# A change to a kernel

A Trainium2 kernel in raw Bass. Each change is traced through the code before it is run; then its result is given, and at the end why.

## The inputs

From the reference program:

~~~python
kernel_name = 'mk_xattn_ffn_d1_seqx_r4_a1f975'
~~~

The reference program's inputs, by name, type and shape:

~~~text
x: float32 [4, 512, 512]
ctx_1024: float32 [4, 512, 256]
L0_xattn_Wq: float32 [512, 512]
L0_xattn_bq: float32 [512]
L0_xattn_Wk: float32 [256, 512]
L0_xattn_bk: float32 [512]
L0_xattn_Wv: float32 [256, 512]
L0_xattn_bv: float32 [512]
L0_xattn_Wkv_dca: float32 [256, 1024]
L0_xattn_bkv_dca: float32 [1024]
L0_xattn_qn_w: float32 [32]
L0_xattn_qn_b: float32 [32]
L0_xattn_kn_w: float32 [32]
L0_xattn_kn_b: float32 [32]
L0_xattn_kn_dca_w: float32 [32]
L0_xattn_kn_dca_b: float32 [32]
L0_xattn_Wo: float32 [512, 512]
L0_xattn_bo: float32 [512]
L0_ffn_gate_w: float32 [64, 512]
L0_ffn_w_gate: float32 [64, 352, 512]
L0_ffn_w_up: float32 [64, 352, 512]
L0_ffn_w_down: float32 [64, 512, 352]
L0_ffn_sh_gate: float32 [704, 512]
L0_ffn_sh_up: float32 [704, 512]
L0_ffn_sh_down: float32 [512, 704]
~~~

## The kernel

This version passes the check below. Parts that the changes do not touch are left out, as marked.

~~~python
from contextlib import ExitStack
import concourse.bass as bass
from concourse import mybir
ALU = mybir.AluOpType
ACT = mybir.ActivationFunctionType
F32 = mybir.dt.float32
F32R = mybir.dt.float32r
I32 = mybir.dt.int32
AX = mybir.AxisListType.X
P = 128
NB, S, D = 4, 512, 512
DY = 256
H, HD = 16, 32
DCA = 16
MAIN = S - DCA
T = S // P
# ... lines 17 to 22 stand in the diff
FCH = [(0, 128), (128, 128), (256, 96)]
SHARED = FS // F
NO_ROW = float(1 << 20)
SC = HD ** -0.5
class Signal:
    def __init__(self, sem, per, first=0):
        self.sem, self.per, self.first = sem, per, first
    def value(self, turn, n):
# ... lines 31 to 37 stand in the diff
        def sem(name):
            return ctx.enter_context(nc.semaphore(name))
        def sig(name, per, first=0):
            return Signal(sem(name), per, first)
        ps = ctx.enter_context(nc.psum_tensor("ps_a", [P, 8, 512], F32))
# ... lines 43 to 51 left out
        prob = sb("prob", [P, 2, T, S])
# ... lines 53 to 57 left out
        wg = sb("wg", [P, DC, E])
# ... lines 59 to 66 stand in the diff
        rstd = sb("rstd", [P, 4])
        ss = sb("ss", [P, 2, T, H])
# ... lines 69 to 95 stand in the diff
        wd_lo = qs[:, 4:8, :].rearrange("p h n -> p (h n)").rearrange("p (c n) -> p c n", c=YC)
        cd = kt[:, 0, 0:YC * NB * DCA].rearrange("p (c n) -> p c n", c=YC)
        bd = kt[:, 1:3, :].rearrange("p t n -> p (t n)")
        cd_hi = qs[:, 8, 0:YC * NB * DCA].rearrange("p (c n) -> p c n", c=YC)
        cd_lo = qs[:, 9, 0:YC * NB * DCA].rearrange("p (c n) -> p c n", c=YC)
# ... lines 101 to 107 left out
        ND = NB * DCA
        with nc.Block() as block:
            @block.sync
            def _(sp):
# ... lines 112 to 133 left out
                sp.dma_start(table.rearrange("(p n) c -> p (n c)", p=P),
                             xh[:, 3, 0:2 * E * CB]).then_inc(tab_out, 16)
                sp.wait_ge(dve_pre, 3)
                sp.dma_start(kvd, kvd_rows[0:ND, :]).then_inc(kvd_out, 16)
                sp.wait_ge(kvd_out, 16)
                sp.wait_ge(tab_out, 16)
# ... lines 140 to 147 stand in the diff
                pool.memset(v_last[:], 0.0)
# ... lines 149 to 164 stand in the diff
                                   fill=1.0, base=-97, pattern=[[0, DCA]], channel_multiplier=1)
                pool.affine_select(out=v_last[:, :, 0, HD:HD + 1], in_=v_last[:, :, 0, HD:HD + 1],
                                   compare_op=ALU.is_ge, fill=1.0, base=-(P - DCA), pattern=[[0, H]],
                                   channel_multiplier=1)
                pool.affine_select(out=v_last[:, :, 1, HD:HD + 1], in_=v_last[:, :, 1, HD:HD + 1],
                                   compare_op=ALU.is_gt, fill=1.0, base=P - DCA, pattern=[[0, H]],
                                   channel_multiplier=-1)
# ... lines 172 to 215 left out
            def _(act):
                act.wait_ge(consts_done, 2)
                act.wait_ge(pe_pre, 1)
                for h in range(H):
                    act.activation(ks[96:128, h, :], kt[96:128, 3, :], ACT.Copy)
                act.drain().then_inc(act_pre, 1)
            @block.tensor
            def _(pe):
                pe.wait_ge(dve_pre, 2)
                for c in range(2):
                    passes = [(a, w, y) for a, w in ((cd_hi, wd_hi), (cd_hi, wd_lo), (cd_lo, wd_hi))
                              for y in range(YC)]
                    for i, (a, w, y) in enumerate(passes):
                        last = pe.matmul(ps[0:ND, c, :], a[:, y, :], w[:, y, c * D:(c + 1) * D],
                                         start=i == 0, stop=i == len(passes) - 1)
                last.then_inc(pe_pre, 1)
# ... lines 232 to 239 left out
        ctx_hi, ctx_lo = sig("ctx_hi", 1), sig("ctx_lo", 1, first=1)
# ... lines 241 to 244 left out
        ss_ready = sig("ss_ready", 2 * T, first=1)
        hstd_ready = sig("hstd_ready", 2)
        qk_norm = sig("qk_norm", 2 * T)
        qk_done = sig("qk_done", 2 * T, first=1)
        hi3_ready = sig("hi3_ready", 2 * T, first=1)
        lo3_ready = sig("lo3_ready", 2 * T, first=1)
# ... lines 251 to 259 left out
        pv_ready = sig("pv_ready", H, first=1)
# ... lines 261 to 263 left out
        att_ready = sig("att_ready", T, first=1)
# ... lines 265 to 281 stand in the diff
        HI_LO = lambda a_hi, a_lo, b_hi, b_lo: ((a_hi, b_hi), (a_hi, b_lo), (a_lo, b_hi))
        PROJ, TRB, STB, POB = 4, 6, 4, 7
# ... lines 284 to 289 stand in the diff
                    sp.dma_start(cT, ins["ctxT"][bass.ds(b, 1)].rearrange("a (c p) n -> p (a c) n", p=P)).then_inc(ctx_in.sem, 16)
                    sp.wait_ge(qk_done.sem, qk_done.value(b, 0))
                    sp.dma_start(kt[P - DCA:P, T - 1, :], kvd[bass.ds(b * DCA, DCA), 0:D]).then_inc(kd_in.sem, 16)
                    sp.wait_ge(pv_ready.sem, pv_ready.value(b, 0))
                    sp.dma_start(v_last[P - DCA:P, :, 1, 0:HD],
                                          kvd[bass.ds(b * DCA, DCA), D:2 * D].rearrange("p (h d) -> p h d", d=HD)).then_inc(vd_in.sem, 16)
                    sp.wait_ge(x1_ready.sem, x1_ready.value(b, T))
# ... lines 297 to 304 stand in the diff
                give_first(pool, "gpsimd")
                with pool.Fori(0, NB) as b:
                    pool.wait_ge(xh_ready.sem, xh_ready.value(b, T))
                    pool.tensor_tensor(x[:], x[:], bc(bo[:].unsqueeze(1), [P, T, D]), ALU.add).then_inc(xb_ready.sem, 1)
                    for u in range(2 * T):
# ... lines 310 to 315 left out
                        pool.tensor_tensor(v, v, bc(lnw[:, i + 1, :].unsqueeze(1), [P, H, HD]), ALU.add).then_inc(qk_done.sem, 1)
                    for h in range(H):
                        pool.wait_ge(pv_taken.sem, pv_taken.value(b, h + 1))
                        if h == 0:
                            pool.wait_ge(lo3_ready.sem, lo3_ready.value(b, T))
# ... lines 321 to 336 stand in the diff
                    dve.bn_stats(bst[:, t, :], x[:, t, :])
# ... lines 338 to 345 left out
            def _(dve):
                give_first(dve, "vector")
                with dve.Fori(0, NB) as b:
# ... lines 349 to 421 left out
                    def residual(t):
                        dve.wait_ge(att_ready.sem, att_ready.value(b, t + 1))
                        dve.tensor_tensor(x[:, t, :], ps[:, PROJ + t % 2, :], x[:, t, :], ALU.add).then_inc(x1_ready.sem, 1)
                        dve.drain()
                    layer_stats(dve, b, residual, 1)
                    for t in range(T):
# ... lines 428 to 497 stand in the diff
# ... lines 498 to 501 left out
            @block.scalar
            def _(act):
                give_first(act, "scalar")
                with act.Fori(0, NB) as b:
# ... lines 506 to 515 left out
                    for half, src in ((0, xh), (1, kt)):
                        for t in range(T):
                            u = half * T + t
                            act.wait_ge(qk_raw.sem, qk_raw.value(b, u + 1))
                            if u >= 2:
# ... lines 521 to 526 stand in the diff
                    for u in range(2 * T):
                        src = xh if u < T else kt
                        act.wait_ge(qk_done.sem, qk_done.value(b, u + 1))
# ... lines 530 to 540 left out
                    for h in range(H):
                        act.wait_ge(nmT_ready.sem, nmT_ready.value(b, h + 1))
                        act.activation(qs[96:128, h, :], ps[0:32, TRB, :], ACT.Copy).then_inc(nmT_in.sem, 1)
                        for c in range(T):
# ... lines 545 to 547 left out
                            act.activation(prob[:, h % 2, c, :], ps[:, STB + c % 2, :], ACT.Exp).then_inc(prob_ready.sem, 1)
# ... lines 549 to 552 left out
                    act.activation(std[:], mv[:, :, 1], ACT.Sqrt, bias=eps5[:]).then_inc(std_ready.sem, 1)
# ... lines 554 to 564 stand in the diff
                    for c in range(DC):
                        for t in range(T):
                            if c == 0:
                                ready(t)
                            last = pe.transpose(ps[:, c, t * P:(t + 1) * P], of[:, t, c * P:(c + 1) * P], ident[:])
                        last.then_inc(tr_ready.sem, 1)
                def product(dst, m, t, pairs, chunks, done):
                    steps = [(l, r, c) for l, r in pairs for c in range(chunks)]
                    for i, (l, r, c) in enumerate(steps):
                        last = pe.matmul(dst, l[:, c, t * P:t * P + m], r[:, c, :],
                                         start=i == 0, stop=i == len(steps) - 1)
                    last.then_inc(done.sem, 1)
                give_first(pe, "tensor")
# ... lines 578 to 585 stand in the diff
                        if u == 0:
                            pe.wait_ge(lo_ready.sem, lo_ready.value(b, DC))
                        if u == T:
                            pe.wait_ge(ctx_lo.sem, ctx_lo.value(b, 1))
# ... lines 590 to 667 left out
                    for t in range(T):
                        for c in range(DC):
# ... lines 670 to 714 stand in the diff
    def __add__(self, n):
        return Item(self.pair, self.q + n, self.items)
# ... lines 717 to 730 left out
class NetworkBuffers:
    def __init__(self, nc, ctx):
        def sb(name, shape, dt=F32):
            return ctx.enter_context(nc.sbuf_tensor(name, shape, dt))
        nb = 2
        self.ps = ctx.enter_context(nc.psum_tensor("ps_c", [P, 8, 512], F32))
# ... lines 737 to 745 left out
        self.ids_g, self.ids_s = sb("ids_g", [P, 2, nb], I32), sb("ids_s", [P, 2, nb], I32)
        self.wsl = sb("wsl", [P, 2, nb])
        self.ident = sb("ident_c", [P, P])
        self.slots = sb("slots", [P, E * CB, 2])
        self.ids = sb("ids", [P, E * CB], I32)
# ... lines 751 to 757 stand in the diff
    sets = 3
    XT0, GU0, Y0 = 0, 2, 5
    def sem(what):
        return ctx.enter_context(nc.semaphore(f"{name}_{what}"))
    def sig(what, per):
        return Signal(sem(what), per)
# ... lines 764 to 780 left out
    passed = sem("passed")
# ... lines 782 to 826 left out
    def scatter(pool, it):
# ... lines 828 to 836 left out
        for k in range(nb):
            pool.indirect_dma_start(
                out=out, out_offset=bass.IndirectOffsetOnAxis(B.ids_s[:, p, k:k + 1], 0),
                in_=B.y[:, p, k, :], in_offset=None, bounds_check=N - 1, oob_is_err=False,
                compute_op=ALU.add).then_inc(added.sem, 16)
    def pool_program(pool):
        def before(it):
            gather(pool, it)
            gather(pool, it + 1)
# ... lines 846 to 851 stand in the diff
        drive(pool, before, slot, after)
    HALVES = [(0, 0), (1, 1)]
    def cut_gu(eng, it, half, act):
# ... lines 855 to 1031 left out
    return dict(sync=sync_program, gpsimd=pool_program, scalar=scalar_program,
                vector=vector_program, tensor=tensor_program)
def third_blocks(nc, ctx, B, over, w_gu, w_d, hbuf, out):
    ps = B.ps
    XT, GU0, Y0 = 0, 1, 4
    p = 0
    def sig(what, per, first=0):
        return Signal(ctx.enter_context(nc.semaphore(f"third_{what}")), per, first)
# ... lines 1040 to 1046 left out
    gu_lo = sig("gu_lo", 2)
    gu_ready, sg_ready = sig("gu_ready", NF), sig("sg_ready", NF)
    h_ready, h_hi, h_lo = sig("h_ready", NF), sig("h_hi", NF), sig("h_lo", NF)
    y_ready, y_taken = sig("y_ready", 1), sig("y_taken", 1)
    passed = ctx.enter_context(nc.semaphore("third_passed"))
    xt = [t[:, p, :, 0:P] for t in (B.xt_hi, B.xt_lo)]
    xt_bank = ps[:, XT, :].rearrange("p (c n) -> p c n", c=DC)
    gate = [ps[0:m, GU0 + c, 0:P] for c, (_, m) in enumerate(FCH)]
    up = [ps[0:m, GU0 + c, P:2 * P] for c, (_, m) in enumerate(FCH)]
    sg, h = ([t[0:m, c % 2, (c // 2) * P:(c // 2 + 1) * P] for c, (_, m) in enumerate(FCH)] for t in (B.sg, B.h))
    hh, hl = ([t[0:m, p, c, 0:P] for c, (_, m) in enumerate(FCH)] for t in (B.h_hi, B.h_lo))
    D_PARTS = [(slice(0, P), slice(0, 2)), (slice(0, FCH[2][1]), slice(2, 3))]
# ... lines 1059 to 1067 stand in the diff
        sp.sem_inc(w_cut.sem, 1)
        def body(j):
            e = expert(sp, j)
            sp.wait_ge(w_cut.sem, w_cut.value(j, 0))
            sp.dma_start(B.raw_gu[:, p].rearrange("p a n -> p (a n)"), w_gu(e)).then_inc(w_in.sem, 16)
            src = w_d(e)
            sp.dma_start(B.raw_d[:, p, 0:2, :], src[0:2 * P, :].rearrange("(c p) n -> p c n", p=P)).then_inc(w_in.sem, 16)
            sp.dma_start(B.raw_d[0:FCH[2][1], p, 2, :], src[2 * P:F, :]).then_inc(w_in.sem, 16)
        each(sp, body)
    def gpsimd(pool):
        def body(j):
            e = expert(pool, j)
# ... lines 1080 to 1097 left out
        def body(j):
            act.wait_ge(w_in.sem, w_in.value(j, 48))
            for half in range(2):
                raw = B.raw_gu[:, p, half].rearrange("p (c f) -> p c f", c=DC)
                act.activation(B.gu_hi[:, p, half], raw, ACT.Copy).then_inc(w_hi.sem, 1)
            act.wait_ge(xt_ready.sem, xt_ready.value(j, 1))
            act.activation(xt[0], xt_bank, ACT.Copy).then_inc(xt_hi.sem, 1)
            act.activation(B.d_hi[0:P, p, 0:2], B.raw_d[0:P, p, 0:2], ACT.Copy)
            act.activation(B.d_hi[0:96, p, 2], B.raw_d[0:96, p, 2], ACT.Copy).then_inc(w_hi.sem, 1)
            for c in range(NF):
                act.wait_ge(gu_ready.sem, gu_ready.value(j, c + 1))
                act.activation(sg[c], gate[c], ACT.Silu).then_inc(sg_ready.sem, 1)
                act.wait_ge(h_ready.sem, h_ready.value(j, c + 1))
                act.activation(hh[c], h[c], ACT.Copy).then_inc(h_hi.sem, 1)
            act.wait_ge(y_ready.sem, y_ready.value(j, 1))
            act.activation(B.y[:, p, 0, :], ps[:, Y0, :], ACT.Copy, scale=B.wsl[:, p, 0:1]).then_inc(y_taken.sem, 1)
        each(act, body)
    def vector(dve):
        def body(j):
            for half in range(2):
                raw = B.raw_gu[:, p, half].rearrange("p (c f) -> p c f", c=DC)
                dve.wait_ge(w_hi.sem, w_hi.value(j, half + 1))
                dve.tensor_tensor(B.gu_lo[:, p, half], raw, B.gu_hi[:, p, half].bitcast(F32),
                                  ALU.subtract).then_inc(gu_lo.sem, 1)
            dve.wait_ge(xt_hi.sem, xt_hi.value(j, 1))
            dve.tensor_tensor(xt[1], xt_bank, xt[0].bitcast(F32), ALU.subtract).then_inc(xt_lo.sem, 1)
            dve.wait_ge(w_hi.sem, w_hi.value(j, 3))
            dve.tensor_tensor(B.d_lo[:, p, 0:2], B.raw_d[:, p, 0:2], B.d_hi[:, p, 0:2].bitcast(F32), ALU.subtract)
            dve.tensor_tensor(B.d_lo[0:96, p, 2], B.raw_d[0:96, p, 2], B.d_hi[0:96, p, 2].bitcast(F32),
                              ALU.subtract).then_inc(w_cut.sem, 1)
            for c in range(NF):
                dve.wait_ge(sg_ready.sem, sg_ready.value(j, c + 1))
                dve.tensor_tensor(h[c], sg[c], up[c], ALU.mult).then_inc(h_ready.sem, 1)
                dve.wait_ge(h_hi.sem, h_hi.value(j, c + 1))
                dve.tensor_tensor(hl[c], h[c], hh[c].bitcast(F32), ALU.subtract).then_inc(h_lo.sem, 1)
        each(dve, body)
    def tensor(pe):
        def body(j):
# ... lines 1136 to 1141 left out
            for c, (o, m) in enumerate(FCH):
                for half, dst in enumerate((gate[c], up[c])):
                    steps = [(w, x, d) for w, x in ((B.gu_hi, xt[0]), (B.gu_hi, xt[1]), (B.gu_lo, xt[0]))
                             for d in range(DC)]
                    for i, (w, x, d) in enumerate(steps):
                        last = pe.matmul(dst, w[:, p, half, d, o:o + m], x[:, d, :],
# ... lines 1148 to 1152 left out
            for i, (a, w, c) in enumerate(steps):
                last = pe.matmul(ps[:, Y0, :], a[c], w[0:FCH[c][1], p, c, :], start=i == 0, stop=i == len(steps) - 1)
# ... lines 1155 to 1172 stand in the diff
                pool.memset(B.xg[:], 0.0)
                pool.memset(B.sh_w[:], 1.0)
                pool.iota(B.sh_ids[:], [[0, SHARED], [P, 2 * blocks]], base=0, channel_multiplier=1)
# ... lines 1176 to 1226 stand in the diff
           L0_ffn_w_up, L0_ffn_w_down, L0_ffn_sh_gate, L0_ffn_sh_up, L0_ffn_sh_down):
# ... lines 1228 to 1244 left out
        w_gu=gate_up(np.asarray(L0_ffn_w_gate), np.asarray(L0_ffn_w_up)),
        w_d=c(np.asarray(L0_ffn_w_down).transpose(0, 2, 1)),
        sh_gu=gate_up(np.asarray(L0_ffn_sh_gate).reshape(SHARED, F, D), np.asarray(L0_ffn_sh_up).reshape(SHARED, F, D)),
        sh_d=c(np.asarray(L0_ffn_sh_down).T.reshape(SHARED, F, D)))
    nc = bacc.Bacc("TRN2", target_bir_lowering=False, num_devices=1)
    ins = {k: nc.dram_tensor(f"in_{k}", a.shape, mybir.dt.from_np(a.dtype), kind="ExternalInput").ap()
           for k, a in arrays.items()}
# ... lines 1252 to 1255 left out
~~~

## The check

Each version is built for the chip and then run in the instruction-level simulator with its race detector on. The run must end, and the outputs must be finite and agree with the reference within bounds. A version can fail by a data race, a semaphore race, a deadlock, NaN or inf, wrong values, a read of memory that it has not written, or a refusal by the build. The simulator fills memory that was never written with NaN and refuses most reads of bytes that still belong to an earlier tile. The race detector takes semaphore waits and drains, with what follows from them, as order. Queue order serves between TensorE's matmuls and transposes, except in the row-tile case below; on another engine it does not order a compute instruction's write after an earlier compute instruction's read, whatever the distance. It also counts as data races, when nothing orders them, two engines on one PSUM bank and 32-partition quadrant, reads included; two matmuls from different row tiles of one tiling mode into one bank and quadrant; and two Pool instructions in which different Q7 cores both read or both write the same 16 partitions, the cores being counted from each operand's start partition. A wait on an engine's compute instruction covers its earlier compute instructions. Most reads of SBUF or PSUM bytes last written under another tensor's name are refused, padding included.

## Change 1, to the kernel above

~~~diff
--- before.py
+++ after.py
@@ -17,6 +17,7 @@
 DC, YC = D // P, DY // P
 E, F, FS, TOPK = 64, 352, 704, 6
 N = NB * S
+TILES = N // P
 CAP = 2 * ((N * TOPK + E - 1) // E)
 CB = CAP // P
 NF = 3
@@ -31,7 +32,7 @@
         return turn * self.per + (n + self.first)
 def bc(ap, shape):
     return ap.broadcast_to(shape)
-def attention_phase(nc, ins, out, hbuf, table, kvd, over):
+def attention_phase(nc, ins, out, hbuf, table, kvd, lgd):
     with ExitStack() as ctx:
         def sb(name, shape, dt=F32):
             return ctx.enter_context(nc.sbuf_tensor(name, shape, dt))
@@ -59,8 +60,6 @@
         bq, bk, bv, bo = (sb(n, [P, D]) for n in ("bq", "bk", "bv", "bo"))
         lnw = sb("lnw", [P, 6, HD])
         ident = sb("ident", [P, P])
-        upper = sb("upper", [P, P])
-        ones = sb("ones", [P, P])
         mv = sb("mv", [P, T, 2])
         bst = sb("bst", [P, T, 6])
         std = sb("std", [P, 4])
@@ -69,27 +68,11 @@
         rz = sb("rz", [P, T, 2])
         pv2 = sb("pv2", [P, 2, T, 2, HD])
         eps5, eps6 = sb("eps5", [P, 1]), sb("eps6", [P, 1])
-        top = sb("top", [P, T, 8])
-        carry = sb("carry", [P, T + 1, E])
-        e3 = sb("e3", [P, E])
-        code8 = sb("code8", [P, T, 8])
-        slot = sb("slot", [P, T, 8], I32)
-        rows = sb("rows", [P, T, TOPK, 2])
-        row_id = sb("row_id", [P, T])
-        lm, zs = sb("lm", [P, T]), sb("zs", [P, T])
         cT = kt[:, 0:YC, :]
         cT_hi, cT_lo = (part3[:, :, :, :].rearrange("p a h d -> p (a h d)")[:, i * YC * S:(i + 1) * YC * S]
                         .rearrange("p (c n) -> p c n", c=YC) for i in range(2))
         sq = prob[:, 1, 0:2, :]
-        router = prob[:, 1].rearrange("p t n -> p (t n)")
-        at = 0
-        boards = []
-        for width in (E + 2, E + 2, E, E, E, E):
-            boards.append(router[:, at:at + T * width].rearrange("p (t e) -> p t e", t=T))
-            at += T * width
-        sco, rep, mask, wn, code, tmp = boards
-        junk = router[:, at:at + E]
-        slot_f = router[:, at + E:at + E + T * 8].rearrange("p (t k) -> p t k", t=T)
+        logits = prob[:, 1, 0, 0:T * E]
         sums = ss[:].rearrange("p a t h -> p (a t h)")
         stage = prob[:, :, :, :].rearrange("p a t n -> p (a t n)")
         wd_hi = qs[:, 0:4, :].rearrange("p h n -> p (h n)").rearrange("p (c n) -> p c n", c=YC)
@@ -140,8 +123,6 @@
             @block.gpsimd
             def _(pool):
                 pool.memset(ident[:], 0.0)
-                pool.memset(upper[:], 1.0)
-                pool.memset(ones[:], 1.0)
                 pool.memset(kt[:, 3, :], 0.0)
                 pool.memset(xh[:, 3, :], 0.0)
                 pool.memset(v_main[:], 1.0)
@@ -149,16 +130,9 @@
                 pool.memset(nmax[:].bitcast(F32), 0.0)
                 pool.memset(eps5[:], 1e-5)
                 pool.memset(eps6[:], 1e-6)
-                pool.memset(carry[:], 0.0)
-                pool.iota(row_id[:], [[P, T]], base=0, channel_multiplier=1,
-                          allow_small_or_imprecise_dtypes=True)
-                pool.iota(e3[:], [[CB, E]], base=1, channel_multiplier=0,
-                          allow_small_or_imprecise_dtypes=True)
                 pool.drain()
                 pool.affine_select(out=ident[:], in_=ident[:], compare_op=ALU.not_equal, fill=1.0, base=0,
                                    pattern=[[-1, P]], channel_multiplier=1)
-                pool.affine_select(out=upper[:], in_=upper[:], compare_op=ALU.is_gt, fill=0.0, base=0,
-                                   pattern=[[1, P]], channel_multiplier=-1)
                 pool.affine_select(out=kt[:, 3, 0:MAIN], in_=kt[:, 3, 0:MAIN], compare_op=ALU.not_equal,
                                    fill=1.0, base=-96, pattern=[[0, MAIN]], channel_multiplier=1)
                 pool.affine_select(out=kt[:, 3, MAIN:S], in_=kt[:, 3, MAIN:S], compare_op=ALU.not_equal,
@@ -265,17 +239,11 @@
         x1_ready = sig("x1_ready", T)
         h2_ready = sig("h2_ready", T)
         logit_ready = sig("logit_ready", 1)
-        lmax_ready = sig("lmax_ready", 1)
-        exp_ready = sig("exp_ready", 1)
-        mask_ready = sig("mask_ready", 1)
-        pos_ready = sig("pos_ready", 1)
-        tab_sent = sig("tab_sent", 1, first=1)
-        slot_ready = sig("slot_ready", 1, first=1)
-        tab_in = sig("tab_in", 16 * T * TOPK)
-        given = dict(vector=(ctx_lo, lo3_ready, ss_ready, slot_ready), gpsimd=(qk_done, tab_sent),
+        logit_taken = sig("logit_taken", 1, first=1)
+        logit_out = sig("logit_out", 16, first=1)
+        given = dict(vector=(ctx_lo, lo3_ready, ss_ready, logit_taken), gpsimd=(qk_done,),
                      tensor=(pv_ready, st_ready, att_ready), scalar=(hi3_ready, hi_ready))
         dve_passed, sp_passed = sem("dve_passed"), sem("sp_passed")
-        passed = sem("passed")
         def give_first(eng, name):
             for s in given[name]:
                 eng.sem_inc(s.sem, 1)
@@ -284,6 +252,7 @@
         with nc.Block() as block:
             @block.sync
             def _(sp):
+                sp.sem_inc(logit_out.sem, 1)
                 with sp.Fori(0, NB) as b:
                     sp.dma_start(x[:], ins["x"][bass.ds(b, 1)].rearrange("a (t p) n -> p (a t) n", p=P)).then_inc(x_in.sem, 16)
                     sp.wait_ge(ctx_lo.sem, ctx_lo.value(b, 0))
@@ -297,8 +266,11 @@
                     sp.dma_start(out[bass.ds(b, 1)].rearrange("a (t p) n -> p (a t) n", p=P), x[:]).then_inc(x1_out.sem, 16)
                     sp.wait_ge(h2_ready.sem, h2_ready.value(b, T))
                     sp.dma_start(hbuf[bass.ds(b * S, S), :].rearrange("(t p) n -> p t n", p=P), xh[:]).then_inc(h2_out.sem, 16)
+                    sp.wait_ge(logit_taken.sem, logit_taken.value(b, 1))
+                    sp.dma_start(lgd[bass.ds(b, 1)].rearrange("a p n -> (a p) n"), logits).then_inc(logit_out.sem, 16)
                     sp.wait_ge(x1_out.sem, x1_out.value(b, 16))
                     sp.wait_ge(h2_out.sem, h2_out.value(b, 16))
+                    sp.wait_ge(logit_out.sem, logit_out.value(b, 16))
                     sp.sem_inc(sp_passed, 1)
             @block.gpsimd
             def _(pool):
@@ -321,16 +293,6 @@
                             pool.wait_ge(hi3_ready.sem, hi3_ready.value(b, T))
                         pool.tensor_tensor(xh[:, :, h * HD:(h + 1) * HD], pv2[:, h % 2, :, 0, :],
                                                         pv2[:, h % 2, :, 1, :], ALU.add).then_inc(head_done.sem, 1)
-                    pool.wait_ge(slot_ready.sem, slot_ready.value(b, 1))
-                    pool.sem_inc(passed, 1)
-                    for t in range(T):
-                        for k in range(TOPK):
-                            pool.indirect_dma_start(
-                                out=table, out_offset=bass.IndirectOffsetOnAxis(slot[:, t, k:k + 1], 0),
-                                in_=rows[:, t, k, :], in_offset=None, bounds_check=E * CAP - 1,
-                                oob_is_err=False).then_inc(tab_in.sem, 16)
-                    pool.wait_ge(tab_in.sem, tab_in.value(b, 16 * T * TOPK))
-                    pool.sem_inc(tab_sent.sem, 1)
             def layer_stats(dve, b, ready, order):
                 for t in range(T):
                     ready(t)
@@ -428,70 +390,7 @@
                         dve.tensor_scalar(xh[:, t, :], x[:, t, :], mv[:, t, 0:1], rstd[:, t:t + 1],
                                                       ALU.subtract, ALU.mult).then_inc(h2_ready.sem, 1)
                     dve.wait_ge(logit_ready.sem, logit_ready.value(b, 1))
-                    logits = ps[:, 5, 0:T * E].rearrange("p (t e) -> p t e", e=E)
-                    dve.tensor_reduce(lm[:], logits, AX, ALU.max, negate=True)
-                    dve.drain().then_inc(lmax_ready.sem, 1)
-                    dve.wait_ge(exp_ready.sem, exp_ready.value(b, 1))
-                    dve.memset(sco[:, :, E:E + 1], -1.0)
-                    dve.memset(sco[:, :, E + 1:E + 2], -2.0)
-                    dve.reciprocal(zs[:], zs[:])
-                    dve.drain()
-                    probs = sco[:, :, 0:E]
-                    dve.tensor_tensor(probs, probs, bc(zs[:].unsqueeze(2), [P, T, E]), ALU.mult)
-                    dve.drain()
-                    for t in range(T):
-                        dve.max(top[:, t, :], sco[:, t, 0:E])
-                    dve.drain()
-                    dve.tensor_reduce(lm[:], top[:, :, 0:TOPK], AX, ALU.add)
-                    dve.memset(top[:, :, 6:7], -1.0)
-                    dve.memset(top[:, :, 7:8], -2.0)
-                    dve.drain()
-                    dve.tensor_scalar(lm[:], lm[:], 1e-20, None, ALU.add)
-                    for t in range(T):
-                        dve.match_replace(rep[:, t, :], top[:, t, :], sco[:, t, :], -3.0)
-                    dve.drain()
-                    dve.reciprocal(lm[:], lm[:])
-                    dve.tensor_scalar(mask, rep[:, :, 0:E], -2.5, None, ALU.is_lt)
-                    dve.tensor_copy(carry[:, 0, :], carry[:, T, :])
-                    dve.drain()
-                    for t in range(T):
-                        dve.tensor_tensor(carry[:, t + 1, :], carry[:, t, :], mask[:, t, :], ALU.add)
-                        dve.drain()
-                    dve.tensor_tensor(wn[:], probs, bc(lm[:].unsqueeze(2), [P, T, E]), ALU.mult).then_inc(mask_ready.sem, 1)
-                    dve.wait_ge(pos_ready.sem, pos_ready.value(b, 1))
-                    pos = ps[:, 5, 0:T * E].rearrange("p (t e) -> p t e", e=E)
-                    dve.tensor_scalar(code, pos, float(E * CB), None, ALU.mult)
-                    dve.tensor_scalar(tmp, pos, float(P) - 0.5, -float(P * E * CB - 1), ALU.is_gt, ALU.mult)
-                    dve.drain()
-                    dve.tensor_tensor(code, code, tmp, ALU.add)
-                    dve.drain()
-                    dve.tensor_scalar(tmp, pos, 2.0 * P - 0.5, -float(P * E * CB - 1), ALU.is_gt, ALU.mult)
-                    dve.drain()
-                    dve.tensor_tensor(code, code, tmp, ALU.add)
-                    dve.drain()
-                    dve.tensor_tensor(code, code, bc(e3[:].unsqueeze(1), [P, T, E]), ALU.add)
-                    dve.tensor_scalar(tmp, pos, float(CAP) - 0.5, None, ALU.is_lt)
-                    dve.drain()
-                    dve.tensor_tensor(tmp, tmp, mask, ALU.mult)
-                    dve.drain()
-                    dve.wait_ge(tab_sent.sem, tab_sent.value(b, 0))
-                    dve.tensor_tensor(code, code, tmp, ALU.mult)
-                    dve.drain()
-                    for t in range(T):
-                        dve.max(code8[:, t, :], code[:, t, :])
-                    dve.drain()
-                    dve.tensor_scalar(slot_f, code8[:], 0.5, NO_ROW, ALU.is_lt, ALU.mult)
-                    dve.tensor_copy(rows[:, :, :, 0], bc(row_id[:].unsqueeze(2), [P, T, TOPK]))
-                    for t in range(T):
-                        for k in range(TOPK):
-                            dve.scalar_tensor_tensor(junk, code[:, t, :], code8[:, t, k:k + 1], wn[:, t, :],
-                                                     ALU.is_equal, ALU.mult, accum_out=rows[:, t, k, 1:2])
-                            dve.drain()
-                    dve.tensor_tensor(slot_f, slot_f, code8[:], ALU.add)
-                    dve.tensor_scalar(row_id[:], row_id[:], float(S), None, ALU.add)
-                    dve.drain()
-                    dve.tensor_scalar(slot[:], slot_f, -1.0, None, ALU.add)
-                    dve.drain().then_inc(slot_ready.sem, 1)
+                    dve.tensor_copy(logits, ps[:, 5, 0:T * E]).then_inc(logit_taken.sem, 1)
                     dve.wait_ge(h2_out.sem, h2_out.value(b, 16))
                     dve.sem_inc(dve_passed, 1)
             def take(act, b, u):
@@ -521,6 +420,7 @@
                                 act.wait_ge(ss_ready.sem, ss_ready.value(b, u - 1))
                             else:
                                 act.wait_ge(ss_ready.sem, ss_ready.value(b, 0))
+                                act.wait_ge(logit_out.sem, logit_out.value(b, 0))
                             act.activation(sq[:, t % 2, :], src[:, t, :], ACT.Square).then_inc(sq_ready.sem, 1)
                         act.wait_ge(ss_ready.sem, ss_ready.value(b, (half + 1) * T))
                         act.activation(ss[:, half], ss[:, half], ACT.Sqrt, bias=eps6[:], scale=1.0 / HD).then_inc(hstd_ready.sem, 1)
@@ -554,11 +454,6 @@
                     for c in range(DC):
                         act.wait_ge(tr_ready.sem, tr_ready.value(b, 2 * DC + c + 1))
                         act.activation(prob[:, 0, c, :], ps[:, c, :], ACT.Copy).then_inc(hi_ready.sem, 1)
-                    act.wait_ge(lmax_ready.sem, lmax_ready.value(b, 1))
-                    for t in range(T):
-                        act.activation(sco[:, t, 0:E], ps[:, 5, t * E:(t + 1) * E], ACT.Exp,
-                                       bias=lm[:, t:t + 1], accum_out=zs[:, t:t + 1])
-                    act.drain().then_inc(exp_ready.sem, 1)
             @block.tensor
             def _(pe):
                 def transpose_rows(b, ready, of, base):
@@ -578,8 +473,7 @@
                 with pe.Fori(0, NB) as b:
                     pe.wait_ge(hi_ready.sem, hi_ready.value(b, 0))
                     transpose_rows(b, lambda t: pe.wait_ge(xh_ready.sem, xh_ready.value(b, t + 1)), xh, 0)
-                    pos_free = slot_ready
-                    pe.wait_ge(pos_free.sem, pos_free.value(b, 0))
+                    pe.wait_ge(logit_taken.sem, logit_taken.value(b, 0))
                     for u in range(3 * T):
                         t = u % T
                         m = P - DCA if u >= T and t == T - 1 else P
@@ -670,45 +564,6 @@
                             last = pe.matmul(ps[:, 5, t * E:(t + 1) * E], prob[:, 0, c, t * P:(t + 1) * P], wg[:, c, :],
                                              start=c == 0, stop=c == DC - 1)
                     last.then_inc(logit_ready.sem, 1)
-                    pe.wait_ge(mask_ready.sem, mask_ready.value(b, 1))
-                    for t in range(T):
-                        pe.matmul(ps[:, 5, t * E:(t + 1) * E], upper[:], mask[:, t, :], start=True, stop=False)
-                        last = pe.matmul(ps[:, 5, t * E:(t + 1) * E], ones[:], carry[:, t, :], start=False, stop=True)
-                    last.then_inc(pos_ready.sem, 1)
-        numbered, counted, marked, ranked, listed = (
-            sem(n) for n in ("numbered", "counted", "marked", "ranked", "listed"))
-        number, place = row_id, e3
-        marks = mask[0:E, 0, :]
-        is_over, rank = lm[0:E, 0:1], lm[0:E, 1:2]
-        with nc.Block() as block:
-            @block.gpsimd
-            def _(pool):
-                pool.iota(number[:, 0:1], [[P, 1]], base=0, channel_multiplier=1,
-                          allow_small_or_imprecise_dtypes=True)
-                pool.iota(place[:], [[1, E]], base=0, channel_multiplier=0,
-                          allow_small_or_imprecise_dtypes=True).then_inc(numbered, 1)
-            @block.tensor
-            def _(pe):
-                pe.matmul(ps[0:E, 0, 0:1], carry[:, T, :], ones[:, 0:1], start=True, stop=True).then_inc(counted, 1)
-                pe.wait_ge(marked, 1)
-                pe.matmul(ps[0:E, 1, 0:1], upper[0:E, 0:E], is_over, start=True, stop=True).then_inc(ranked, 1)
-                pe.wait_ge(marked, 2)
-                pe.wait_ge(numbered, 1)
-                pe.matmul(ps[0:1, 2, 0:E], number[0:E, 0:1], marks, start=True, stop=True)
-                pe.matmul(ps[0:1, 2, E:E + 1], ones[0:E, 0:1], is_over, start=True, stop=True).then_inc(listed, 1)
-            @block.vector
-            def _(dve):
-                dve.wait_ge(counted, 1)
-                dve.tensor_scalar(is_over, ps[0:E, 0, 0:1], 2.0 * P + 0.5, None, ALU.is_gt)
-                dve.drain().then_inc(marked, 1)
-                dve.wait_ge(ranked, 1)
-                dve.tensor_copy(rank, ps[0:E, 1, 0:1])
-                dve.drain()
-                dve.wait_ge(numbered, 1)
-                dve.tensor_scalar(marks, place[0:E, :], rank, is_over, ALU.is_equal, ALU.mult)
-                dve.drain().then_inc(marked, 1)
-                dve.wait_ge(listed, 1)
-                dve.tensor_copy(over[0:1, :], ps[0:1, 2, 0:E + 1])
 class Item:
     def __init__(self, pair, q, items):
         self.pair, self.q, self.items = pair, q, items
@@ -751,7 +606,7 @@
         self.w = sb("w", [P, E * CB])
         self.sh_ids = sb("sh_ids", [P, SHARED * (N // (2 * P)) * 2], I32)
         self.sh_w = sb("sh_w", [P, SHARED * (N // (2 * P)) * 2])
-def network_section(nc, ctx, B, name, items, wide, ids, weights, w_gu, w_d, weight_of, hbuf, out):
+def network_section(nc, ctx, B, name, items, wide, ids, weights, w_gu, w_d, weight_of, hbuf, out, send=None):
     nb = 2
     W = nb * P
     ps = B.ps
@@ -846,6 +701,11 @@
         def slot(it):
             gather(pool, it + 2)
             scatter(pool, it - 1)
+            if send and isinstance(it.pair, int) and it.pair == 0:
+                for parity in range(2):
+                    send(pool, 2 * it.q + parity, parity, it.q > 0)
+            elif send and not isinstance(it.pair, int):
+                send(pool, it.e + 2, it.parity, True)
         def after(it):
             scatter(pool, it)
             pool.wait_ge(added.sem, added.value(it.e, 16 * nb))
@@ -1059,9 +919,12 @@
     def each(eng, body):
         LONG = N * TOPK // (2 * P + 1)
         many = eng.value_load(over[0:1, E:E + 1], min_val=0, max_val=E)
-        with eng.Fori(0, LONG) as j:
-            with eng.If(many > j):
-                body(j)
+        with eng.Fori(0, -(-LONG // 8)) as group:
+            with eng.If(many > group * 8):
+                with eng.Fori(0, 8) as i:
+                    j = group * 8 + i
+                    with eng.If(many > j):
+                        body(j)
     def expert(eng, j):
         return eng.value_load(over[0:1, bass.ds(j, 1)], min_val=0, max_val=E - 1)
     def sync(sp):
@@ -1155,18 +1018,172 @@
             last.then_inc(y_ready.sem, 1)
         each(pe, body)
     return dict(sync=sync, gpsimd=gpsimd, scalar=scalar, vector=vector, tensor=tensor)
-def network_phase(nc, ins, out, hbuf, table, over):
+class RouterPlan:
+    def __init__(self, nc, ctx):
+        def sb(name, shape, dt=F32):
+            return ctx.enter_context(nc.sbuf_tensor(name, shape, dt))
+        self.slot = sb("slot", [P, TILES, 8], I32)
+        self.rows = sb("rows", [P, TILES, TOPK, 2])
+        self.over = sb("over", [P, E + 1], I32)
+        self.slot_now, self.rows_now = sb("slot_now", [P, 2, 8], I32), sb("rows_now", [P, 2, TOPK, 2])
+        self.tab_in = ctx.enter_context(nc.semaphore("tab_in"))
+        self.tab_copied = ctx.enter_context(nc.semaphore("tab_copied"))
+        self.passed = ctx.enter_context(nc.semaphore("tab_passed"))
+    def send(self, pool, table, i, parity, before):
+        per = 16 * TOPK
+        if before:
+            pool.wait_ge(self.tab_in, i * per - per)
+        pool.tensor_copy(self.slot_now[:, parity], self.slot[:, bass.ds(i, 1)].rearrange("p a k -> p (a k)"))
+        pool.tensor_copy(self.rows_now[:, parity].rearrange("p k c -> p (k c)"),
+                         self.rows[:, bass.ds(i, 1)].rearrange("p a k c -> p (a k c)")).then_inc(self.tab_copied, 1)
+        pool.wait_ge(self.tab_copied, i + 1)
+        pool.sem_inc(self.passed, 1)
+        for k in range(TOPK):
+            pool.indirect_dma_start(
+                out=table, out_offset=bass.IndirectOffsetOnAxis(self.slot_now[:, parity, k:k + 1], 0),
+                in_=self.rows_now[:, parity, k, :], in_offset=None, bounds_check=E * CAP - 1,
+                oob_is_err=False).then_inc(self.tab_in, 16)
+def router(nc, ctx, ps, plan, lgd):
+    def sb(name, shape, dt=F32):
+        return ctx.enter_context(nc.sbuf_tensor(name, shape, dt))
+    def sem(name):
+        return ctx.enter_context(nc.semaphore(name))
+    sco, rep = sb("sco", [P, TILES, E + 2]), sb("rep", [P, TILES, E + 2])
+    lg, mask, wn, code, tmp = (sb(n, [P, TILES, E]) for n in ("lg", "mask", "wn", "code", "tmp"))
+    top, code8, slot_f = (sb(n, [P, TILES, 8]) for n in ("top", "code8", "slot_f"))
+    carry = sb("carry", [P, TILES + 1, E])
+    e3, place, number = sb("e3", [P, E]), sb("place", [P, E]), sb("number", [P, TILES])
+    lm, zs = sb("lm", [P, TILES]), sb("zs", [P, TILES])
+    upper, ones = sb("upper", [P, P]), sb("ones", [P, P])
+    marks, is_over, rank = sb("marks", [P, E]), sb("is_over", [P, 1]), sb("rank", [P, 1])
+    consts_ready, logits_in, less_max, exp_ready, mask_ready, pos_ready, counted, marked, ranked, listed = (
+        sem("router_" + n) for n in ("consts_ready", "logits_in", "less_max", "exp_ready", "mask_ready",
+                                     "pos_ready", "counted", "marked", "ranked", "listed"))
+    probs = sco[:, :, 0:E]
+    pos = ps[:, 0:2, :].rearrange("p a (t e) -> p (a t) e", e=E)
+    with nc.Block() as block:
+        @block.sync
+        def _(sp):
+            sp.dma_start(lg[:].rearrange("p (b t) e -> p b (t e)", b=NB),
+                         lgd.rearrange("b p n -> p b n")).then_inc(logits_in, 16)
+        @block.gpsimd
+        def _(pool):
+            pool.memset(upper[:], 1.0)
+            pool.memset(ones[:], 1.0)
+            pool.memset(carry[:, 0, :], 0.0)
+            pool.memset(sco[:, :, E:E + 1], -1.0)
+            pool.memset(sco[:, :, E + 1:E + 2], -2.0)
+            pool.iota(number[:], [[P, TILES]], base=0, channel_multiplier=1,
+                      allow_small_or_imprecise_dtypes=True)
+            pool.iota(e3[:], [[CB, E]], base=1, channel_multiplier=0,
+                      allow_small_or_imprecise_dtypes=True)
+            pool.iota(place[:], [[1, E]], base=0, channel_multiplier=0,
+                      allow_small_or_imprecise_dtypes=True)
+            pool.drain()
+            pool.affine_select(out=upper[:], in_=upper[:], compare_op=ALU.is_gt, fill=0.0, base=0,
+                               pattern=[[1, P]], channel_multiplier=-1)
+            pool.drain().then_inc(consts_ready, 1)
+        @block.scalar
+        def _(act):
+            act.wait_ge(less_max, 1)
+            act.wait_ge(consts_ready, 1)
+            act.activation(probs, lg[:], ACT.Exp).then_inc(exp_ready, 1)
+        @block.tensor
+        def _(pe):
+            pe.wait_ge(consts_ready, 1)
+            pe.wait_ge(mask_ready, 1)
+            for t in range(TILES):
+                pe.matmul(pos[:, t, :], upper[:], mask[:, t, :], start=True, stop=False)
+                last = pe.matmul(pos[:, t, :], ones[:], carry[:, t, :], start=False, stop=True)
+            last.then_inc(pos_ready, 1)
+            pe.matmul(ps[0:E, 2, 0:1], carry[:, TILES, :], ones[:, 0:1], start=True, stop=True).then_inc(counted, 1)
+            pe.wait_ge(marked, 1)
+            pe.matmul(ps[0:E, 3, 0:1], upper[0:E, 0:E], is_over[0:E], start=True, stop=True).then_inc(ranked, 1)
+            pe.wait_ge(marked, 2)
+            pe.matmul(ps[0:1, 4, 0:E], number[0:E, 0:1], marks[0:E], start=True, stop=True)
+            pe.matmul(ps[0:1, 4, E:E + 1], ones[0:E, 0:1], is_over[0:E], start=True, stop=True).then_inc(listed, 1)
+        @block.vector
+        def _(dve):
+            dve.wait_ge(logits_in, 16)
+            dve.tensor_reduce(lm[:], lg[:], AX, ALU.max)
+            dve.drain()
+            dve.tensor_tensor(lg[:], lg[:], bc(lm[:].unsqueeze(2), [P, TILES, E]), ALU.subtract).then_inc(less_max, 1)
+            dve.wait_ge(exp_ready, 1)
+            dve.tensor_reduce(zs[:], probs, AX, ALU.add)
+            dve.drain()
+            dve.reciprocal(zs[:], zs[:])
+            dve.drain()
+            dve.tensor_tensor(probs, probs, bc(zs[:].unsqueeze(2), [P, TILES, E]), ALU.mult)
+            dve.drain()
+            for t in range(TILES):
+                dve.max(top[:, t, :], sco[:, t, 0:E])
+            dve.drain()
+            dve.tensor_reduce(lm[:], top[:, :, 0:TOPK], AX, ALU.add)
+            dve.memset(top[:, :, 6:7], -1.0)
+            dve.memset(top[:, :, 7:8], -2.0)
+            dve.drain()
+            dve.tensor_scalar(lm[:], lm[:], 1e-20, None, ALU.add)
+            for t in range(TILES):
+                dve.match_replace(rep[:, t, :], top[:, t, :], sco[:, t, :], -3.0)
+            dve.drain()
+            dve.reciprocal(lm[:], lm[:])
+            dve.tensor_scalar(mask[:], rep[:, :, 0:E], -2.5, None, ALU.is_lt)
+            dve.wait_ge(consts_ready, 1)
+            dve.drain()
+            for t in range(TILES):
+                dve.tensor_tensor(carry[:, t + 1, :], carry[:, t, :], mask[:, t, :], ALU.add)
+                dve.drain()
+            dve.tensor_tensor(wn[:], probs, bc(lm[:].unsqueeze(2), [P, TILES, E]), ALU.mult).then_inc(mask_ready, 1)
+            dve.wait_ge(pos_ready, 1)
+            dve.tensor_scalar(code[:], pos, float(E * CB), None, ALU.mult)
+            dve.tensor_scalar(tmp[:], pos, float(P) - 0.5, -float(P * E * CB - 1), ALU.is_gt, ALU.mult)
+            dve.drain()
+            dve.tensor_tensor(code[:], code[:], tmp[:], ALU.add)
+            dve.drain()
+            dve.tensor_scalar(tmp[:], pos, 2.0 * P - 0.5, -float(P * E * CB - 1), ALU.is_gt, ALU.mult)
+            dve.drain()
+            dve.tensor_tensor(code[:], code[:], tmp[:], ALU.add)
+            dve.drain()
+            dve.tensor_tensor(code[:], code[:], bc(e3[:].unsqueeze(1), [P, TILES, E]), ALU.add)
+            dve.tensor_scalar(tmp[:], pos, float(CAP) - 0.5, None, ALU.is_lt)
+            dve.drain()
+            dve.tensor_tensor(tmp[:], tmp[:], mask[:], ALU.mult)
+            dve.drain()
+            dve.tensor_tensor(code[:], code[:], tmp[:], ALU.mult)
+            dve.drain()
+            for t in range(TILES):
+                dve.max(code8[:, t, :], code[:, t, :])
+            dve.drain()
+            dve.tensor_scalar(slot_f[:], code8[:], 0.5, NO_ROW, ALU.is_lt, ALU.mult)
+            dve.tensor_copy(plan.rows[:, :, :, 0], bc(number[:].unsqueeze(2), [P, TILES, TOPK]))
+            for k in range(TOPK):
+                for t in range(TILES):
+                    dve.scalar_tensor_tensor(tmp[:, t, :], code[:, t, :], code8[:, t, k:k + 1], wn[:, t, :],
+                                             ALU.is_equal, ALU.mult, accum_out=plan.rows[:, t, k, 1:2])
+                dve.drain()
+            dve.tensor_tensor(slot_f[:], slot_f[:], code8[:], ALU.add)
+            dve.wait_ge(counted, 1)
+            dve.tensor_scalar(is_over[0:E], ps[0:E, 2, 0:1], 2.0 * P + 0.5, None, ALU.is_gt)
+            dve.drain().then_inc(marked, 1)
+            dve.tensor_scalar(plan.slot[:], slot_f[:], -1.0, None, ALU.add)
+            dve.wait_ge(ranked, 1)
+            dve.tensor_copy(rank[0:E], ps[0:E, 3, 0:1])
+            dve.drain()
+            dve.tensor_scalar(marks[0:E], place[0:E, :], rank[0:E], is_over[0:E], ALU.is_equal, ALU.mult)
+            dve.drain().then_inc(marked, 1)
+            dve.wait_ge(listed, 1)
+            dve.tensor_copy(plan.over[0:1, :], ps[0:1, 4, 0:E + 1])
+def network_phase(nc, ins, out, hbuf, table, lgd):
     outer = ExitStack()
     with outer as ctx:
         B = NetworkBuffers(nc, ctx)
+        plan = RouterPlan(nc, ctx)
+        with ExitStack() as router_ctx:
+            router(nc, router_ctx, B.ps, plan, lgd)
         outf = out.rearrange("b s n -> (b s) n")
         tab_loaded, made = (ctx.enter_context(nc.semaphore(n)) for n in ("tab_loaded", "made"))
         blocks = N // (2 * P)
         with nc.Block() as block:
-            @block.sync
-            def _(sp):
-                sp.dma_start(B.slots[:].rearrange("p n c -> p (n c)"),
-                             table.rearrange("(p n) c -> p (n c)", p=P)).then_inc(tab_loaded, 16)
             @block.gpsimd
             def _(pool):
                 pool.memset(B.ident[:], 0.0)
@@ -1176,51 +1193,55 @@
                 pool.drain()
                 pool.affine_select(out=B.ident[:], in_=B.ident[:], compare_op=ALU.not_equal, fill=1.0,
                                    base=0, pattern=[[-1, P]], channel_multiplier=1)
+        shared = network_section(
+            nc, ctx, B, "shared", SHARED * blocks, 2, B.sh_ids, B.sh_w,
+            lambda e: ins["sh_gu"][bass.ds(e, 1)].rearrange("a p n -> p (a n)"),
+            lambda e: ins["sh_d"][bass.ds(e, 1)].rearrange("a f n -> (a f) n"),
+            lambda it: it.e // blocks, hbuf, outf, lambda pool, *tile: plan.send(pool, table, *tile))
+        expert_gu = lambda e: ins["w_gu"][bass.ds(e, 1)].rearrange("a p n -> p (a n)")
+        expert_d = lambda e: ins["w_d"][bass.ds(e, 1)].rearrange("a f n -> (a f) n")
+        experts = network_section(nc, ctx, B, "expert", E, CB, B.ids, B.w, expert_gu, expert_d,
+                                  lambda it: it.e, hbuf, outf)
+        thirds = third_blocks(nc, ctx, B, plan.over, expert_gu, expert_d, hbuf, outf)
+        def run(section):
+            with nc.Block() as block:
+                @block.sync
+                def _(sp):
+                    section["sync"](sp)
+                @block.gpsimd
+                def _(pool):
+                    section["gpsimd"](pool)
+                @block.scalar
+                def _(act):
+                    section["scalar"](act)
+                @block.vector
+                def _(dve):
+                    section["vector"](dve)
+                @block.tensor
+                def _(pe):
+                    section["tensor"](pe)
+        run(shared)
+        with nc.Block() as block:
+            @block.sync
+            def _(sp):
+                sp.wait_ge(plan.tab_in, TILES * TOPK * 16)
+                sp.dma_start(B.slots[:].rearrange("p n c -> p (n c)"),
+                             table.rearrange("(p n) c -> p (n c)", p=P)).then_inc(tab_loaded, 16)
             @block.vector
             def _(dve):
                 dve.wait_ge(tab_loaded, 16)
                 dve.tensor_copy(B.ids[:], B.slots[:, :, 0])
                 dve.tensor_copy(B.w[:], B.slots[:, :, 1])
-        shared = network_section(
-            nc, ctx, B, "shared", SHARED * blocks, 2, B.sh_ids, B.sh_w,
-            lambda e: ins["sh_gu"][bass.ds(e, 1)].rearrange("a p n -> p (a n)"),
-            lambda e: ins["sh_d"][bass.ds(e, 1)].rearrange("a f n -> (a f) n"),
-            lambda it: it.e // blocks, hbuf, outf)
-        expert_gu = lambda e: ins["w_gu"][bass.ds(e, 1)].rearrange("a p n -> p (a n)")
-        expert_d = lambda e: ins["w_d"][bass.ds(e, 1)].rearrange("a f n -> (a f) n")
-        experts = network_section(nc, ctx, B, "expert", E, CB, B.ids, B.w, expert_gu, expert_d,
-                                  lambda it: it.e, hbuf, outf)
-        thirds = third_blocks(nc, ctx, B, over, expert_gu, expert_d, hbuf, outf)
-        for sections in ((shared,), (experts,), (thirds,)):
-            with nc.Block() as block:
-                @block.sync
-                def _(sp):
-                    for section in sections:
-                        section["sync"](sp)
-                @block.gpsimd
-                def _(pool):
-                    for section in sections:
-                        section["gpsimd"](pool)
-                @block.scalar
-                def _(act):
-                    for section in sections:
-                        section["scalar"](act)
-                @block.vector
-                def _(dve):
-                    for section in sections:
-                        section["vector"](dve)
-                @block.tensor
-                def _(pe):
-                    for section in sections:
-                        section["tensor"](pe)
+        run(experts)
+        run(thirds)
 def program(nc, ins, out):
     with ExitStack() as ctx:
-        over = ctx.enter_context(nc.sbuf_tensor("over", [P, E + 1], I32))
         hbuf = nc.dram_tensor("h2_rows", [N, D], F32, kind="Internal").ap()
         table = nc.dram_tensor("slot_table", [E * CAP, 2], F32, kind="Internal").ap()
         kvd = nc.dram_tensor("kv_dca", [NB * DCA, 2 * D], F32, kind="Internal").ap()
-        attention_phase(nc, ins, out, hbuf, table, kvd, over)
-        network_phase(nc, ins, out, hbuf, table, over)
+        lgd = nc.dram_tensor("logits", [NB, P, T * E], F32, kind="Internal").ap()
+        attention_phase(nc, ins, out, hbuf, table, kvd, lgd)
+        network_phase(nc, ins, out, hbuf, table, lgd)
 def kernel(x, ctx_1024, L0_xattn_Wq, L0_xattn_bq, L0_xattn_Wk, L0_xattn_bk, L0_xattn_Wv, L0_xattn_bv,
            L0_xattn_Wkv_dca, L0_xattn_bkv_dca, L0_xattn_qn_w, L0_xattn_qn_b, L0_xattn_kn_w, L0_xattn_kn_b,
            L0_xattn_kn_dca_w, L0_xattn_kn_dca_b, L0_xattn_Wo, L0_xattn_bo, L0_ffn_gate_w, L0_ffn_w_gate,
~~~

### Trace

1. The diff, in order.
- `TILES = N // P` = 16. `attention_phase` takes `lgd` in place of `over`.
- Attention loses `upper`, `ones`, the router tiles and the `boards` aliases. `logits = prob[:, 1, 0, 0:T * E]` is new.
- Pool setup loses the memsets, iotas and select of the removed tiles.
- `logit_taken` (first=1) and `logit_out` (per 16, first=1) replace the router signals.
- SP sends logits to `lgd`. Pool's table scatter goes. DVE copies bank 5. ACT gains a `logit_out` wait and loses the Exp. PE waits `logit_taken` and loses the position matmuls. The counting Block goes.
- `network_section` gains `send`. `each` is nested in groups of 8.
- `RouterPlan`, `router` and `run` are new. The table load moves after the shared section.

2. Does bank 5 stay safe? PE waits `logit_taken.value(b, 0)` = b+1. `give_first` gives 1, and the DVE copy adds 1 per batch. At b=0 the wait is 1, at b=1 it is 2, after batch 0's copy, and at b=3 it is 4. SP waits value(b,1) = b+2, which is met by that batch's copy. Both counts close.

3. Who else touches `prob[:, 1, 0]`? `sq` and the odd heads' probabilities lie there. DVE writes logits after `logit_ready`, behind PE's attention matmuls. The next batch's Square waits `logit_out.value(b, 0)` = 16b+1: 1, 17, 33, 49. SP's initial `sem_inc` gives the 1, and each DMA gives 16. Batch b's DMA follows `logit_taken`, which follows that batch's Squares, so its increments cannot meet the wait early. The skill's DMA rules ask for a dedicated semaphore that is 0 at the first DMA. The seed of 1 departs from that advice, but the arithmetic holds: 17 needs the seed and all 16. A residual doubt stays about a builder check, which no line shows.

4. What left with the removed attention blocks? Pool no longer waits for `tab_in`, and its next trip starts at `xh_ready`. The `slot_ready` wait on PE is replaced by `logit_taken`, after which DVE has no further read of bank 5. The counting Block's inputs are all recreated in `router`.

5. Router, first writers. `lg` comes from `lgd`, after SP's `logit_out` waits and the end of the attention Block. `match_replace` reads the columns E and E+1 of `sco` before DVE's own `wait_ge(consts_ready, 1)`. Is that a race with Pool's memsets? ACT waits `consts_ready` before Exp, and DVE waits `exp_ready`, so the memsets are already ordered. `carry[:, 0, :]` is covered in the same way; `carry[:, 1..16]` are written by DVE with drains before PE's `mask_ready`.

6. Router PSUM. `pos` takes 16*64 = 1024 floats, exactly banks 0 and 1; tile 7 ends bank 0 and tile 8 begins bank 1. Each group closes before the next `start=True`. While DVE reads banks 0 and 1, PE writes bank 2, then bank 3 after `marked` 1 and bank 4 after `marked` 2. DVE reads 2, 3 and 4 after `counted`, `ranked` and `listed`. No bank is shared.

7. Router DVE hazards. `tmp` is rewritten as the junk output in the k loop, after drains; each k ends in a drain. `slot_f` is written, drained through the loop, added, drained at `marked`, then read. `lm` is reused only after `exp_ready`. Values: `number` is t*128+p, the global row when tile = 4b+t, matching `lg`'s `(b t)` split. The softmax and code steps are the old ones over 16 tiles.

8. Third blocks: LONG = 12288 // 257 = 47, so 6 groups of 8 give j = 0..47. `many > j` guards each body, and `bass.ds(47, 1)` lies inside 65 columns. The waits use j as before.

9. Send coverage. Items are 2*8 = 16. The first pair sends tiles 0,1 at q=0 and 2,3 at q=1. Later items send `it.e + 2`: e=2 gives 4, e=13 gives 15. The `drive` loop is left out; peeling the first and last pair gives exactly 16 tiles, and SP's wait of 16*6*16 = 1536 fits that.

10. Send, the staging buffers. `slot_now` and `rows_now` have two parities, and `per` = 96. Tiles 0 and 1 go with `before` false, so 12 indirect DMAs, 192 increments on the single `tab_in`, may be in flight. Tile 2 waits `i * per - per` = 96 and then overwrites parity 0, which tile 0's six DMAs read. Tile 4 waits 288 with 384 issued; tile 15 waits 1344 with 1440 issued. Each wait leaves one whole tile outstanding.

11. Must those 96 come from tile 0? Tile 1's six DMAs also give 96 on the same semaphore, and any mixture meets the wait. Is something else ordering tile 1 after tile 0? Tile 1's `send` has `before` false; `tab_copied` counts only the Pool copies, `passed` is only an increment here, and the gather and scatter calls use other semaphores. They are all issued from Pool, yet the Trainium skill's DMA page says that two DMAs through one engine or queue are not ordered and that completion across the 16 engines is not ordered. It names this very case: with two DMAs in flight on one semaphore, a wait for the earlier can be filled by early completions of the later, and it asks for one semaphore per in-flight slot. So the wait does not single out tile 0, and the Pool copy into `rows_now[:, 0]` may land while tile 0's read is outstanding.

12. Could the copy be sound nonetheless? If SWDGE DMAs on one queue counted as completing in order, 96 would mean tile 0. No printed line gives that order. The old scatter waited for the full `16 * T * TOPK` with nothing else outstanding, and the printed `added` wait in `after` takes a whole item. The partial `tab_in` wait is new.

13. `tab_copied` reaches i+1 from Pool's second copy, and the wait covers the first copy; this closes. Both copies start at partition 0, so each Q7 core keeps its own partitions. Space: the router adds about 36 KiB beside the network buffers, whose total cannot be formed from the printed lines.

14. Weighing: the attention handover, router, third blocks and tile count hold. The weak place is `pool.wait_ge(self.tab_in, i * per - per)`, which different DMAs' increments can meet, first at tile 2. It is a wait on a mixed semaphore before it is a data race on `rows_now`. The forecast is a semaphore race; a pass stays possible if the detector counts one Pool queue's DMAs as ordered.

Verdict before the run: it fails with a semaphore race (chance of passing: 38 in 100).

### Result

The version failed with a semaphore race.

~~~text
SemaphoreRace: Pool (I-3244) waits for semaphore $154 tab_in >= 96, which can be met by Pool (I-3184) (incremented it to 16), Pool (I-3187) (incremented it to 32), Pool (I-3190) (incremented it to 48), Pool (I-3193) (incremented it to 64), Pool (I-3196) (incremented it to 80), Pool (I-3199) (incremented it to 96) and also by Pool (I-3206) (incremented it to 112), Pool (I-3209) (incremented it to 128), Pool (I-3212) (incremented it to 144), Pool (I-3215) (incremented it to 160), Pool (I-3218) (incremented it to 176), Pool (I-3221) (incremented it to 192): on hardware the wait may pass after either.
~~~

## Trying a fix

Step 11 found it: I-3244 is tile 2's wait for 96. I-3184 to I-3199 are tile 0's six DMAs, I-3206 to I-3221 tile 1's, all on `tab_in`. Each parity needs its own semaphore, waited to its full count before its staging is rewritten; SP's final wait must cover both.

~~~diff
--- before.py
+++ after.py
@@ -1027,5 +1027,5 @@
         self.over = sb("over", [P, E + 1], I32)
         self.slot_now, self.rows_now = sb("slot_now", [P, 2, 8], I32), sb("rows_now", [P, 2, TOPK, 2])
-        self.tab_in = ctx.enter_context(nc.semaphore("tab_in"))
+        self.tab_in = [ctx.enter_context(nc.semaphore(f"tab_in_{parity}")) for parity in range(2)]
         self.tab_copied = ctx.enter_context(nc.semaphore("tab_copied"))
         self.passed = ctx.enter_context(nc.semaphore("tab_passed"))
@@ -1033,5 +1033,5 @@
         per = 16 * TOPK
         if before:
-            pool.wait_ge(self.tab_in, i * per - per)
+            pool.wait_ge(self.tab_in[parity], i * (per // 2) - parity * (per // 2))
         pool.tensor_copy(self.slot_now[:, parity], self.slot[:, bass.ds(i, 1)].rearrange("p a k -> p (a k)"))
         pool.tensor_copy(self.rows_now[:, parity].rearrange("p k c -> p (k c)"),
@@ -1043,5 +1043,5 @@
                 out=table, out_offset=bass.IndirectOffsetOnAxis(self.slot_now[:, parity, k:k + 1], 0),
                 in_=self.rows_now[:, parity, k, :], in_offset=None, bounds_check=E * CAP - 1,
-                oob_is_err=False).then_inc(self.tab_in, 16)
+                oob_is_err=False).then_inc(self.tab_in[parity], 16)
 def router(nc, ctx, ps, plan, lgd):
     def sb(name, shape, dt=F32):
@@ -1225,5 +1225,6 @@
             @block.sync
             def _(sp):
-                sp.wait_ge(plan.tab_in, TILES * TOPK * 16)
+                for parity in range(2):
+                    sp.wait_ge(plan.tab_in[parity], TILES // 2 * TOPK * 16)
                 sp.dma_start(B.slots[:].rearrange("p n c -> p (n c)"),
                              table.rearrange("(p n) c -> p (n c)", p=P)).then_inc(tab_loaded, 16)
~~~

Tile i waits 48 * (i - parity): tile 2 for 96, tile 3 for 96, tile 15 for 672. Each is the whole count issued earlier on that semaphore, and later increments follow the wait. SP takes 768 from each. One semaphore is added. The patch likely relies on `it.parity` being a Python integer equal to the tile's parity. A later fault in the expert or third sections may have been hidden, but their waits close on the printed lines. Chance of passing: 83 in 100.

The patched version passed the check.

The run confirms two things: the race is gone, and SP's waits for 768 on each semaphore are met. The patched version was not run on a chip. The patch cures the fault: tile i + 2 now waits for tile i's own transfers. It keeps the two staging buffers and tiles of both parities in flight, and gives up nothing but one more semaphore. That `it.parity` matches the tile's parity was a guess at left-out lines, marked likely; the run agrees with it. Separate semaphores are not the only cure: by the same rule a wait for `i * per` on the one `tab_in` would also remove the race, but no earlier tile would then be in flight at the rewrite. The try's remark that the waits of the expert and third sections close on the printed lines went too far, because parts of both are left out; the passing run is what shows that they are met. The seed of 1 on `logit_out`, which step 3 questioned, is still there.

## Why change 1 failed

The deciding rule is in the Trainium skill's DMA page: DMAs in flight that share a semaphore can fill an earlier one's count. Tile 1's increments are ordered neither after tile 2's wait nor after tile 0's increments, so they can meet that wait. Before the change, Pool waited for the whole count of a batch before `tab_sent`, and DVE waited for `tab_sent` before it rewrote `rows`; a full count could not be met by other transfers.

By that page a chip could be harmed too: `rows_now` could be overwritten while tile 0's transfers still read it, corrupting the table.

The trace in hindsight. The cause was found in steps 10 and 11, and their counts hold: tile 4 waits 288 of 384, tile 15 waits 1344 of 1440. Step 7 is wrong in one detail: the softmax steps are not the old ones, because the maximum is now subtracted on DVE and the sum is taken by `tensor_reduce`, in place of the `bias` and `accum_out` of the old Exp. The result is meant to be the same.

Step 9's tile coverage guessed at the left-out `drive` loop; the patched version ends with 768 met on each semaphore, as eight tiles of each parity require. Step 12's doubt, whether one Pool queue counts as ordered, is settled by the message for this wait: it does not make tile 0's increments come before tile 1's. The failing version was itself built and ran as far as this race, so step 3's doubt about a builder refusal and step 13's open space sum close for this check.

To carry over. When transfers in flight share a semaphore, compare each wait with every increment on that semaphore that is not ordered after the wait. If the wait counts fewer, the increments it leaves out must be ordered after those it counts. Otherwise wait for all of them, or give each in-flight slot its own semaphore and wait for its full count.
